# A change to a kernel

A Trainium2 kernel in raw Bass. Each change is traced through the code before it is run; then its result is given, and at the end why.

## The inputs

The reference program's inputs, by name, type and shape:

~~~text
L0_attn_x: float32 [4, 2048, 512]
L0_attn_W_kv_down: float32 [512, 128]
L0_attn_W_k_up: float32 [128, 512]
L0_attn_W_v_up: float32 [128, 512]
L0_attn_W_q: float32 [512, 512]
L0_attn_W_q_rope: float32 [512, 32]
L0_attn_W_k_rope: float32 [128, 32]
L0_attn_W_o: float32 [512, 512]
L0_ffn_W_r: float32 [512, 512]
L0_ffn_W_k: float32 [512, 512]
L0_ffn_W_v: float32 [512, 512]
L0_ffn_mu_r: float32 [512]
L0_ffn_mu_k: float32 [512]
L0_c: float32 [4, 512]
L0_wmod: float32 [512, 3072]
~~~

## The kernel

This version passes the check below. Parts that the changes do not touch are left out, as marked.

~~~python
from contextlib import ExitStack
import concourse.bass as bass
from concourse import mybir
F32 = mybir.dt.float32
F32R = mybir.dt.float32r
BF16 = mybir.dt.bfloat16
ALU = mybir.AluOpType
ACT = mybir.ActivationFunctionType
AX_X = mybir.AxisListType.X
P = 128
NB, T, D = 4, 2048, 512
NH, HD, DR = 16, 32, 32
DC = 128
CH = 512
NCH = NB * T // CH
TCH = T // CH
NC = D // P
TB = CH // P
GH = P // HD
NG = NH // GH
NU = NG * NB
SCALE = (HD + DR) ** -0.5
# ... lines 23 to 26 left out
def waits(eng, *pairs):
    pairs = [(sem, v if isinstance(v, int) else eng.snap(v)) for sem, v in pairs]
    for sem, v in pairs:
        eng.wait_ge(sem, v)
def wait_alone(eng, sem, value, mark):
    eng.wait_ge(sem, value)
    eng.sem_inc(mark, 1)
def three_pass(mm, out, stat, mov, first=True, last=True):
    mm(out, stat[0], mov[0], start=first, stop=False)
    mm(out, stat[1], mov[0], start=False, stop=False)
    return mm(out, stat[0], mov[1], start=False, stop=last)
def setup(nc, keep, dram, scratch, prj):
    with ExitStack() as ctx:
        sb = lambda n, s, d: ctx.enter_context(nc.sbuf_tensor("mod_" + n, s, d))
        sem = lambda n: ctx.enter_context(nc.semaphore("mod_" + n))
# ... lines 42 to 47 left out
        ps_col = ctx.enter_context(nc.psum_tensor("mod_ps_col", [P, 4, NC, NB], F32))
        ps_row = ctx.enter_context(nc.psum_tensor("mod_ps_row", [NB, 6, D], F32))
        c_in, w_in = sem("c_in"), [sem(f"w_in{part}") for part in range(6)]
        e_done, v_chain, s_ready = sem("e_done"), sem("v_chain"), sem("s_ready")
        col_ready, row_ready, gate_ready, gate_stored = sem("col_ready"), sem("row_ready"), sem("gate_ready"), sem("gate_stored")
        fill, filled, rows_ready = sem("fill"), sem("filled"), sem("rows_ready")
# ... lines 54 to 56 left out
        def _(sp):
            for c in range(NC):
                sp.dma_start(c_t[:, c, :], dram["c"][:, c * P:(c + 1) * P].rearrange("b p -> p b"), allow_slow_non_contiguous=True).then_inc(c_in, 16)
            for part in COLUMN_PARTS + GATE_PARTS:
                cols = slice(part * D, (part + 1) * D)
                sp.dma_start(wmod[:, :, cols], dram["wmod"].rearrange("(c p) n -> p c n", p=P)[:, :, cols]).then_inc(w_in[part], 16)
# ... lines 63 to 74 left out
        def _(pool):
            pool.memset(keep["ident_f"][:], 0.0).then_inc(fill, 1)
            pool.memset(keep["ident_b"][:], 0.0).then_inc(fill, 1)
            pool.memset(keep["mask_kq"][:], 0.0).then_inc(fill, 1)
            pool.memset(keep["mask_qk"][:], 0.0).then_inc(fill, 1)
            pool.wait_ge(fill, 4)
            for name in ("ident_f", "ident_b"):
                pool.affine_select(out=keep[name][:], in_=keep[name][:], compare_op=ALU.not_equal, fill=1.0,
                                   base=0, pattern=[[-1, P]], channel_multiplier=1).then_inc(filled, 1)
            pool.affine_select(out=keep["mask_kq"][:], in_=keep["mask_kq"][:], compare_op=ALU.is_ge, fill=MASKED,
                               base=0, pattern=[[1, P]], channel_multiplier=-1).then_inc(filled, 1)
            pool.affine_select(out=keep["mask_qk"][:], in_=keep["mask_qk"][:], compare_op=ALU.is_ge, fill=MASKED,
                               base=CH - P, pattern=[[-1, CH]], channel_multiplier=1).then_inc(filled, 1)
        @block.vector
        def _(dve):
# ... lines 90 to 94 left out
            dve.memset(keep["minus_half"][:], -0.5)
            dve.memset(keep["ones32"][:], 1.0)
            link(dve.memset(keep["carry_flag"][:], 1.0))
            for n in range(0, NCH, TCH):
                dve.memset(keep["carry_flag"][:, n:n + 1], 0.0)
            dve.wait_ge(e_done, 1)
            link(dve.tensor_scalar(e_t[:], e_t[:], 1.0, None, ALU.add))
            link(dve.reciprocal(e_t[:], e_t[:]))
            dve.tensor_tensor(s_t[:], c_t[:], e_t[:], ALU.mult).then_inc(s_ready, 1)
            for i, part in enumerate(COLUMN_PARTS):
                dve.wait_ge(row_ready, i + 1)
                dve.tensor_copy(rows[:, i, :], ps_row[:, part, :]).then_inc(rows_ready, 1)
            dve.wait_ge(col_ready, 4)
            for i, plus in enumerate((0.0, 1.0, 0.0, 1.0)):
                for b in range(NB):
                    dve.tensor_scalar(keep["mod"][:, i, :, b * TCH:(b + 1) * TCH],
                                      ps_col[:, i, :, b:b + 1].broadcast_to([P, NC, TCH]), plus, None, ALU.add)
# ... lines 112 to 115 left out
            link(dve.tensor_scalar(graw[:], graw[:], 0.0, 2.0, ALU.is_ge, ALU.mult))
            link(dve.tensor_scalar(graw[:], graw[:], -1.0, None, ALU.add))
            dve.scalar_tensor_tensor(out=gate[:], in0=gabs[:], scalar=0.25, in1=graw[:],
                                     op0=ALU.max, op1=ALU.mult).then_inc(gate_ready, 1)
            for i, (raw, (hi, lo)) in enumerate(prj["weights"]):
# ... lines 121 to 123 left out
        def _(pe):
            pe.wait_ge(s_ready, 1)
            for part in COLUMN_PARTS + GATE_PARTS:
                pe.wait_ge(w_in[part], 16)
                for c in range(NC):
                    mm = pe.matmul(ps_row[:, part, :], s_t[:, c, :], wmod[:, c, part * D:(part + 1) * D],
                                   start=(c == 0), stop=(c == NC - 1))
                mm.then_inc(row_ready, 1)
            pe.wait_ge(filled, 4)
            for i in range(4):
                pe.wait_ge(rows_ready, i + 1)
                for c in range(NC):
                    mm = pe.transpose(ps_col[:, i, c, :], rows[:, i, c * P:(c + 1) * P], keep["ident_f"][0:NB, 0:NB])
                mm.then_inc(col_ready, 1)
# ... lines 138 to 156 left out
def projection_buffers(nc, ctx):
    sb = lambda n, s, d: ctx.enter_context(nc.sbuf_tensor("prj_" + n, s, d))
# ... lines 159 to 166 left out
def projection(nc, keep, dram, scratch, prj):
    with ExitStack() as ctx:
        sb = lambda n, s, d: ctx.enter_context(nc.sbuf_tensor("prj_" + n, s, d))
        sem = lambda n: ctx.enter_context(nc.semaphore("prj_" + n))
# ... lines 171 to 186 left out
        ps_t = ctx.enter_context(nc.psum_tensor("prj_ps_t", [P, NC, CH], F32))
        ps = ctx.enter_context(nc.psum_tensor("prj_ps_proj", [P, 4, CH], F32))
# ... lines 189 to 197 left out
        IDX = {g: i for i, g in enumerate(GRP)}
        USES = [len(range(s, NGRP, 4)) for s in range(4)]
        HI = {g: i + 1 for i, g in enumerate(g for g in GRP if g not in ("qr", "kr") and g[0] != "v")}
# ... lines 201 to 208 left out
        sp_mark, dve_mark = sem("sp_mark"), sem("dve_mark")
        block = ctx.enter_context(nc.Block())
        @block.sync
        def _(sp):
# ... lines 213 to 219 left out
            def body(n, load_x, load_tab):
                if load_x:
                    wait_alone(sp, xn_ready, TB * (n + 1) + TB, sp_mark)
                    sp.dma_start(x_sb[:], x_v[n + 2]).then_inc(x_in, 16)
                wait_alone(sp, hi_ready, len(HI) * n + HI["q3"], sp_mark)
                sp.dma_start(to["q_hi"][n], as_f32(q[0][:])).then_inc(st_q, 16)
                wait_alone(sp, *was_taken("q3", n), sp_mark)
                wait_alone(sp, *was_taken("q2", n), sp_mark)
                wait_alone(sp, *was_taken("q1", n), sp_mark)
                wait_alone(sp, *was_taken("q0", n), sp_mark)
                sp.dma_start(to["q_lo"][n], as_f32(q[1][:])).then_inc(st_q, 16)
                wait_alone(sp, rot_hi, 2 * n + 2, sp_mark)
# ... lines 232 to 235 left out
                wait_alone(sp, rot_lo, 2 * n + 2, sp_mark)
                for j in range(2):
                    sp.dma_start(to_r[1][j][n], as_f32(rot[1][:, j, None, :]).broadcast_to([DR, NG, CH])).then_inc(st_r, 16)
                wait_alone(sp, hi_ready, len(HI) * n + HI["k3"], sp_mark)
                sp.dma_start(to["k_hi"][n], as_f32(k[0][:])).then_inc(st_k, 16)
                for g in ("k3", "k2", "k1", "k0"):
                    wait_alone(sp, *was_taken(g, n), sp_mark)
                sp.dma_start(to["k_lo"][n], as_f32(k[1][:])).then_inc(st_k, 16)
                for g in ("v0", "v1", "v2", "v3"):
                    wait_alone(sp, *was_taken(g, n), sp_mark)
# ... lines 246 to 253 left out
        def _(dve):
            for t in taken:
                dve.sem_inc(t, 1)
            def layernorm(n):
# ... lines 258 to 260 left out
                wait_alone(dve, bn_done, TB * n + TB, dve_mark)
# ... lines 262 to 264 left out
                dve.tensor_scalar(veps[:], mv[:, :, 1], EPS, None, ALU.add).then_inc(veps_done, 1)
# ... lines 266 to 272 left out
            def modulate(n, reuse):
                for c in range(NC):
# ... lines 275 to 277 left out
                    dve.tensor_scalar(h_f[:, c, :], ps_t[:, c, :], keep["mod"][:, 1, c, bass.ds(n, 1)],
                                      keep["mod"][:, 0, c, bass.ds(n, 1)], ALU.mult, ALU.add).then_inc(hf_ready, 1)
            def rotate(g, j, n, reuse):
# ... lines 281 to 290 left out
                dve.tensor_tensor(rot_f[:, j, :], rot_a[:, j, :], rot_b[:, j, :], ALU.add).then_inc(rot_sum, 1)
# ... lines 292 to 297 left out
            def body(n, nxt, reuse):
# ... lines 299 to 301 left out
                if nxt:
# ... lines 303 to 306 left out
                if nxt:
# ... lines 308 to 312 left out
                if nxt:
# ... lines 314 to 325 left out
        def _(act):
# ... lines 327 to 347 left out
            def body(n, nxt):
# ... lines 349 to 360 left out
                for c in range(NC):
                    if nxt:
# ... lines 363 to 372 left out
        def _(pool):
            def inv_std(n):
                pool.wait_ge(veps_done, n + 1)
                pool.tensor_tensor(rstd[:], veps[:], keep["minus_half"][:], ALU.pow).then_inc(rstd_done, 1)
# ... lines 377 to 383 left out
            def body(n, nxt):
                if nxt:
# ... lines 386 to 388 left out
                if nxt:
# ... lines 390 to 396 left out
        def _(pe):
            mm = pe.matmul
            def transposes(n, reuse):
# ... lines 400 to 402 left out
                for c in range(NC):
                    for m in range(TB):
                        last = pe.transpose(ps_t[:, c, m * P:(m + 1) * P], xn[:, m, c * P:(c + 1) * P], keep["ident_f"][:])
                    last.then_inc(t_ready, 1)
            def over_channels(g, w, lo_col, width, n):
                pe.wait_ge(*bank_free(g, n))
                for c in range(NC):
                    if IDX[g] == 0:
                        pe.wait_ge(hlo_ready, NC * n + c + 1)
                    last = three_pass(mm, ps[0:width, IDX[g] % 4, :],
                                      [a[:, c, lo_col:lo_col + width] for a in w], [a[:, c, :] for a in h],
                                      first=(c == 0), last=(c == NC - 1))
                last.then_inc(grp_ready, 1)
            def from_latent(g, stat, mov, width, n):
                pe.wait_ge(*bank_free(g, n))
                three_pass(mm, ps[0:width, IDX[g] % 4, :], stat, mov).then_inc(grp_ready, 1)
            def body(n, nxt):
# ... lines 420 to 422 left out
                over_channels("qr", w_qr, 0, 2 * DR, n)
                product_q(0)
                pe.wait_ge(*was_taken("c", n))
                from_latent("kr", [a[:] for a in w_kr], [a[:] for a in ckv], 2 * DR, n)
                product_q(1)
                product_k(0)
                product_q(2)
                product_k(1)
                if nxt:
                    transposes(n + 1, True)
                product_q(3)
                product_k(2)
                product_k(3)
                for m in range(TB):
                    from_latent(f"v{m}", [a[:, m * P:(m + 1) * P] for a in ckv], [a[:, 1, :] for a in w_up], P, n)
            transposes(0, False)
            with pe.Fori(0, NCH - 1) as n:
                body(n, True)
            body(NCH - 1, False)
STEPS = [TB * (j + 1) for j in range(TCH)]
FIRST = [sum(STEPS[:j]) for j in range(TCH)]
NSTEP = sum(STEPS)
RING = 5
SBANKS = 2
MSLOTS = 2
KR = HD + DR
SHARE_OF = ("TTTT", "GGGTGGGG", "GGGTGGGTGGGG", "GGGTGGGTGGGTGGGG")
def step_width(s):
    j = max(j for j in range(TCH) if FIRST[j] <= s)
    return CH - max(0, s - FIRST[j] - TB * j) * P
def sum_shares():
    out = []
    for j, owners in enumerate(SHARE_OF):
        mine = [i for i, o in enumerate(owners) if o == "G"]
# ... lines 457 to 485 stand in the diff
        sb = lambda n, s, d: ctx.enter_context(nc.sbuf_tensor("att_" + n, s, d))
        sem = lambda n: ctx.enter_context(nc.semaphore("att_" + n))
        k_a = sb("k_a", [P, GH, T], F32R)
        k_b = sb("k_b", [2 * HD + 1, GH, T], F32R)
        q_a = [sb(f"q_a{j}", [P, GH, CH], F32R) for j in range(TCH)]
        q_b = [sb(f"q_b{j}", [2 * HD + 1, GH, CH], F32R) for j in range(TCH)]
        v = sb("v", [P, TCH, TB, P], F32)
        probs = [sb(f"probs{i}", [P, GH, CH], F32) for i in range(RING)]
        k_next = sb("k_next", [P, GH, CH], F32R)
        sum_g = sb("sum_g", [P, GH, CH], F32)
        piece_max = sb("piece_max", [P, TCH, GH * TB, TCH], F32)
        row_max = sb("row_max", [P, TCH, GH * TB], F32)
        neg_max = sb("neg_max", [GH * TB, TCH, P], F32R)
        o_raw, rden, o_sb = (sb(n, [P, CH], F32) for n in ("o_raw", "rden", "o_sb"))
        ps_s = [ctx.enter_context(nc.psum_tensor(f"att_ps_s{i}", [P, CH], F32)) for i in range(SBANKS)]
        ps_o = ctx.enter_context(nc.psum_tensor("att_ps_o", [P, CH], F32))
        ps_d = ctx.enter_context(nc.psum_tensor("att_ps_d", [P, CH], F32))
        ps_m = ctx.enter_context(nc.psum_tensor("att_ps_m", [P, MSLOTS, 2, CH], F32))
        q_in = [sem(f"q_in{j}") for j in range(TCH)]
        k_in = [sem(f"k_in{j}") for j in range(TCH)]
        v_in = [sem(f"v_in{j}") for j in range(TCH)]
        m_in = [sem(f"m_in{j}") for j in range(TCH)]
        scores_ready = sem("scores_ready")
        probs_ready = sem("probs_ready")
        pv_done = sem("pv_done")
        sum_added = sem("sum_added")
        o_copied = sem("o_copied")
        den_ready = sem("den_ready")
        rden_ready = sem("rden_ready")
        kn_in = sem("kn_in")
        o_ready = sem("o_ready")
        o_stored = sem("o_stored")
# ... lines 518 to 523 stand in the diff
                 + [(1, "turn")])
        NPIECE = len(ORDER)
        assert NSTEP % RING == 0
        NAHEAD = len(AHEAD)
# ... lines 528 to 533 stand in the diff
        def denominators_ready(u, j):
            if j not in CLOSED:
                return pv_done, NSTEP * u + FIRST[j] + STEPS[j] + RING
            return den_ready, len(CLOSED) * u + CLOSED.index(j) + 2
        DEN_AT = {min(FIRST[j] + STEPS[j] + 1, NSTEP): j for j in range(TCH)}
        STEP_OF = [(j, i) for j in range(TCH) for i in range(STEPS[j])]
        def kept_items(s, nxt):
            return [it for it in PLAN[s] if nxt or not for_next(it)]
        def turned(u, j):
# ... lines 543 to 549 stand in the diff
            heads = {a: scratch[a].rearrange("n (h r) t -> n r h t", h=GH) for a in ("q_hi", "q_lo", "k_hi", "k_lo")}
            def rotary(a, i):
                return scratch[a][i][:, None, :].broadcast_to([DR, GH, CH])
            def load_q(u, j):
                i = TCH * u + j
                for row, src in ((0, heads["q_hi"][i]), (HD, rotary("qr_hi", i)),
                                 (2 * HD, heads["q_hi"][i]), (3 * HD, rotary("qr_hi", i))):
                    sp.dma_start(as_f32(q_a[j][row:row + HD, :, :]), src).then_inc(q_in[j], 16)
                for row, src in ((0, heads["q_lo"][i]), (HD, rotary("qr_lo", i))):
                    sp.dma_start(as_f32(q_b[j][row:row + HD, :, :]), src).then_inc(q_in[j], 16)
            def load_keys(dst, i, done):
                for odd in range(2):
                    hi_at, lo_at = (KR, 0) if odd else (0, KR)
                    for row, src in ((hi_at, heads["k_hi"][i]), (hi_at + HD, rotary("kr_hi", i)),
                                     (lo_at, heads["k_lo"][i]), (lo_at + HD, rotary("kr_lo", i))):
                        sp.dma_start(as_f32(dst[row:row + HD, odd::2, :]), src[:, odd::2, :]).then_inc(done, 16)
            def load_k(u, j):
                i = TCH * u + j
                load_keys(k_a[:, :, j * CH:(j + 1) * CH], i, k_in[j])
                for row, src in ((0, heads["k_hi"][i]), (HD, rotary("kr_hi", i))):
                    sp.dma_start(as_f32(k_b[row:row + HD, :, j * CH:(j + 1) * CH]), src).then_inc(k_in[j], 16)
            def load_k_next(u):
                load_keys(k_next[:], TCH * u, kn_in)
            def load_v(u, j):
                sp.dma_start(v[:, j, :, :], scratch["v"][TCH * u + j]).then_inc(v_in[j], 16)
            def place_max(u, j):
                wait_alone(sp, piece_taken, turned(u, j), sp_mark)
                sp.dma_start(as_f32(q_b[j][2 * HD:2 * HD + 1, :, :]).rearrange("o h (r t) -> o (h r) t", t=P),
                             as_f32(neg_max[:, j, :])).then_inc(m_in[j], 16)
            def store_o(u, j):
                wait_alone(sp, o_ready, TCH * u + j + 2, sp_mark)
                sp.dma_start(scratch["o"][TCH * u + j], o_sb[:]).then_inc(o_stored, 16)
            def body(u, nxt):
                if nxt:
                    load_k_next(u + 1)
                for j in range(TCH - 1):
                    if j >= 1:
                        place_max(u, j + 1)
                    if nxt:
                        wait_alone(sp, scores_ready, GH * (NSTEP * u + FIRST[j] + STEPS[j]), sp_mark)
# ... lines 590 to 601 stand in the diff
                if nxt:
                    place_max(u + 1, 1)
            load_k_next(0)
            for j in range(TCH):
                load_q(0, j)
                load_k(0, j)
                load_v(0, j)
            place_max(0, 0)
            place_max(0, 1)
            with sp.Fori(0, NU - 1) as u:
                body(u, True)
            body(NU - 1, False)
            sp.wait_ge(o_stored, 16 * NU * TCH + 1)
        @block.scalar
        def _(act):
            act.sem_inc(probs_ready, SBANKS)
            act.sem_inc(o_copied, 1)
            def exponentials(u, j, i):
                s = FIRST[j] + i
                c0 = max(0, i - TB * j) * P
                old = (s - RING) % NSTEP
                for hh in range(GH):
                    act.wait_ge(scores_ready, GH * (NSTEP * u + s) + hh + 1)
                    if hh == 0:
                        need = [(pv_done, NSTEP * u + s + 1)]
                        if SHARE_OF[STEP_OF[old][0]][STEP_OF[old][1]] != "T":
                            need.append((sum_added, summed(u if s >= RING else u - 1, *STEP_OF[old])))
                        waits(act, *need)
                    act.activation(probs[s % RING][:, hh, c0:CH], ps_s[(GH * s + hh) % SBANKS][:, c0:CH], ACT.Exp,
                                   scale=SCALE).then_inc(probs_ready, 1)
            def take_output(u, j):
                act.wait_ge(pv_done, NSTEP * u + FIRST[j] + STEPS[j] + RING)
                act.wait_ge(o_ready, TCH * u + j + 1)
                act.copy(o_raw[:], ps_o[:]).then_inc(o_copied, 1)
            def body(u):
                for j in range(TCH):
                    for i in range(STEPS[j]):
# ... lines 639 to 645 left out
        def _(dve):
# ... lines 647 to 649 left out
            def maxima(u, items, place):
                for n, item in enumerate(items):
                    j, seq, slot = item[0], NPIECE * u + place + n, (place + n) % MSLOTS
                    if item[-1] == j:
                        wait_alone(dve, piece_ready, seq + 1, dve_mark)
                    else:
                        dve.wait_ge(piece_ready, seq + 1)
                    if item[1] == "turn":
                        dve.tensor_scalar(neg_max[:, j, :], ps_m[0:GH * TB, slot, 0, 0:P], -1.0, None,
                                          ALU.mult).then_inc(piece_taken, 1)
                        continue
                    _, hp, r, kc = item
                    if kc < j:
                        first = 2 * hp * TB + r
                        dve.tensor_reduce(piece_max[:, j, first:first + TB + 1:TB, kc], ps_m[:, slot, :, :], AX_X,
                                          ALU.max).then_inc(piece_taken, 1)
                    else:
                        width = (r + 1) * P
                        for odd in range(2):
                            at = (2 * hp + odd) * TB + r
                            last = dve.tensor_tensor_reduce(ps_m[:, slot, odd, 0:width], ps_m[:, slot, odd, 0:width],
                                                            keep["mask_qk"][:, CH - width:CH], 1.0, MASKED, ALU.add, ALU.max,
                                                            piece_max[:, j, at, kc:kc + 1])
                        last.then_inc(piece_taken, 1)
                    if item == max_pieces(j)[-1]:
                        dve.wait_ge(piece_taken, seq + 1)
                        dve.tensor_reduce(row_max[:, j, :], piece_max[:, j, :, 0:j + 1], AX_X, ALU.max).then_inc(max_ready, 1)
            def invert(u, j, r):
                if r == 0:
                    waits(dve, denominators_ready(u, j), (o_ready, TCH * u + j + 1))
                dve.reciprocal(rden[:, r * P:(r + 1) * P], ps_d[:, r * P:(r + 1) * P]).then_inc(rden_ready, 1)
            def normalise(u, j):
                waits(dve, (rden_ready, TB * (TCH * u + j + 2)), (o_copied, TCH * u + j + 2), (o_stored, 16 * (TCH * u + j) + 1))
                dve.tensor_tensor(o_sb[:], o_raw[:], rden[:], ALU.mult).then_inc(o_ready, 1)
            def body(u, nxt):
                place = NAHEAD
                extras = {s: [] for s in range(NSTEP + 1)}
                for s, j in DEN_AT.items():
                    for r in range(TB):
                        extras[min(s + 1 + r // 2, NSTEP)].append(lambda j=j, r=r: invert(u, j, r))
                    extras[min(s + 2, NSTEP)].append(lambda j=j: normalise(u, j))
                for s in range(NSTEP + 1):
                    items, extra = kept_items(s, nxt), extras[s]
                    for n in range(len(extra) + 1):
                        part = items[len(items) * n // (len(extra) + 1):len(items) * (n + 1) // (len(extra) + 1)]
                        if s == NSTEP:
                            part = items if n == 0 else []
                        maxima(u, part, place)
                        place += len(part)
                        if n < len(extra):
                            extra[n]()
            maxima(0, AHEAD, 0)
            with dve.Fori(0, NU - 1) as u:
                body(u, True)
            body(NU - 1, False)
        @block.gpsimd
        def _(pool):
# ... lines 707 to 724 stand in the diff
        def _(pe):
            mm = pe.matmul
            pe.sem_inc(pv_done, RING)
            def loads(u):
                return 6 * 16 * (u + 1)
            def key_loads(u):
                return 10 * 16 * (u + 1)
            def maximum(unit, item, place, u):
                j, slot = item[0], place % MSLOTS
                if place >= MSLOTS:
                    used = place - MSLOTS
                    if NAHEAD <= place < NAHEAD + MSLOTS:
                        used = max(used, max(p for p in range(NAHEAD, NAHEAD + NPIECE) if p % MSLOTS == slot) - NPIECE)
                    pe.wait_ge(piece_taken, NPIECE * unit + used + 1)
                if item[1] == "turn":
                    pe.wait_ge(max_ready, TCH * u + j + 1)
                    pe.transpose(ps_m[0:GH * TB, slot, 0, 0:P], row_max[:, j, :], keep["ident_f"][:]).then_inc(piece_ready, 1)
                    return
                _, hp, r, kc = item
                if hp == 0 and r == 0:
                    if kc == 0:
                        pe.wait_ge(q_in[j], loads(u))
                    if for_next(item) and kc == 0:
                        pe.wait_ge(kn_in, 8 * 16 * (u + 1))
                    else:
                        pe.wait_ge(k_in[kc], key_loads(u))
                width = CH if kc < j else (r + 1) * P
                for odd in range(2):
                    hh, rows = 2 * hp + odd, slice(KR * odd, KR * odd + KR)
# ... lines 754 to 783 stand in the diff
                              start=start, stop=stop, skip_group_check=True)
                return last
            ones = lambda hh: keep["ones32"][:]
# ... lines 787 to 798 stand in the diff
                    if first:
                        pe.wait_ge(rden_ready, TB * (TCH * u + j + 1))
                    last = over_keys(ps_d, ones, probs[s % RING], start=first,
                                     stop=(j not in CLOSED and i == STEPS[j] - 1), c0=c0)
                last.then_inc(pv_done, 1)
            def close_denominators(u, j):
                if "T" not in SHARE_OF[j]:
                    pe.wait_ge(rden_ready, TB * (TCH * u + j + 1))
                pe.wait_ge(sum_added, summed(u, j, SHARE_OF[j].rindex("G")))
                last = over_keys(ps_d, ones, sum_g, start=("T" not in SHARE_OF[j]), stop=True)
                last.then_inc(den_ready, 1)
            def body(u, nxt):
                place = NAHEAD
# ... lines 812 to 826 stand in the diff
            for place, item in enumerate(AHEAD):
                maximum(0, item, place, 0)
            pe.wait_ge(ones_ready, 1)
            with pe.Fori(0, NU - 1) as u:
                body(u, True)
            body(NU - 1, False)
def feedforward(nc, keep, dram, scratch, out):
    with ExitStack() as ctx:
        sb = lambda n, s, d: ctx.enter_context(nc.sbuf_tensor("ffn_" + n, s, d))
        sem = lambda n: ctx.enter_context(nc.semaphore("ffn_" + n))
        pair = lambda n, s: (sb(n + "_hi", s, F32R), sb(n + "_lo", s, F32R))
        w_o, w_r, w_k, w_v = (pair(n, [P, NC, D]) for n in ("w_o", "w_r", "w_k", "w_v"))
        mu = sb("mu", [P, 2, NC], F32)
        gate = sb("gate", [P, NB, 2, D], F32)
        att_f = sb("att_f", [P, NG, CH], F32)
        att = pair("att", [P, NG, CH])
        x_sb = sb("x_sb", [P, TB, D], F32)
        x1 = sb("x1", [P, TB, D], F32)
        x1_kept = sb("x1_kept", [P, TB, D], F32)
        stats = sb("stats", [P, TB, 6], F32)
        mv = sb("mv", [P, TB, 2], F32)
        veps = sb("veps", [P, TB], F32)
        rstd = sb("rstd", [P, TB], F32)
        h2 = sb("h2", [P, NC, 1 + CH], F32)
        diff = sb("diff", [P, NC, CH], F32)
        mix_f = sb("mix_f", [P, 2, 2, CH], F32)
        mix_r, mix_k = pair("mix_r", [P, NC, CH]), pair("mix_k", [P, NC, CH])
        gate_r = sb("gate_r", [P, TB, D], F32)
        relu = sb("relu", [P, 2, CH], F32)
        act_f = sb("act_f", [P, 2, CH], F32)
        ps_t = ctx.enter_context(nc.psum_tensor("ffn_ps_t2", [P, NC, CH], F32))
        ps = ctx.enter_context(nc.psum_tensor("ffn_ps_ffn", [P, 4, CH], F32))
        xn = diff
        w_raw = (diff, x1, x1_kept, gate_r)
# ... lines 861 to 875 left out
        IDX = {g: i for i, g in enumerate(GRP)}
# ... lines 877 to 888 left out
        dve_mark, pool_mark, sp_mark = sem("dve_mark"), sem("pool_mark"), sem("sp_mark")
        block = ctx.enter_context(nc.Block())
        @block.sync
        def _(sp):
# ... lines 893 to 911 left out
            def body(n, ahead):
                if ahead:
                    wait_alone(sp, att_lo, NG * (n + 2), sp_mark)
                    sp.dma_start(att_f[:], att_v[n + 2]).then_inc(att_in, 16)
                    wait_alone(sp, x1_ready, TB * (n + 2), sp_mark)
                    sp.dma_start(x_sb[:], x_v[n + 2]).then_inc(x_in, 16)
                wait_alone(sp, y_ready, TB * n + TB + 1, sp_mark)
# ... lines 919 to 925 left out
        def _(dve):
# ... lines 927 to 940 left out
            def layernorm(n):
# ... lines 942 to 944 left out
                wait_alone(dve, bn_done, TB * n + TB, dve_mark)
# ... lines 946 to 948 left out
                dve.tensor_scalar(veps[:], mv[:, :, 1], EPS, None, ALU.add).then_inc(veps_done, 1)
# ... lines 950 to 954 left out
            def carry(n, reuse):
# ... lines 956 to 958 left out
                dve.tensor_scalar(h2[:, :, 0:1], h2[:, :, CH:CH + 1], keep["carry_flag"][:, bass.ds(n, 1)], None,
                                  ALU.mult).then_inc(carry_ready, 1)
                dve.wait_ge(carry_ready, n + 2)
            def modulate(n, c):
                dve.wait_ge(t_ready, NC * n + c + 1)
                dve.tensor_scalar(h2[:, c, 1:1 + CH], ps_t[:, c, :], keep["mod"][:, 3, c, bass.ds(n, 1)],
                                  keep["mod"][:, 2, c, bass.ds(n, 1)], ALU.mult, ALU.add).then_inc(h2_ready, 1)
# ... lines 966 to 970 left out
            def mix(n, c, j):
# ... lines 972 to 975 left out
                dve.scalar_tensor_tensor(out=mix_f[:, c % 2, j, :], in0=diff[:, c, :], scalar=mu[:, j, c:c + 1],
                                         in1=h2[:, c, 0:CH], op0=ALU.mult, op1=ALU.add).then_inc(mix_ready[j], 1)
# ... lines 978 to 1009 left out
            def body(n, nxt):
                if nxt:
                    attention_out(n + 1)
                    layernorm(n + 1)
                for m in range(NC):
                    key_relu(n, m)
                    if m == 1 and nxt:
                        normalise(n + 1)
                if nxt:
# ... lines 1019 to 1038 left out
        def _(act):
# ... lines 1040 to 1057 left out
            def body(n, nxt, after):
# ... lines 1059 to 1069 left out
                if nxt:
                    mix_high(n + 1, 0)
                    if after:
# ... lines 1073 to 1078 left out
            for i, w in enumerate((w_r, w_k, w_v)):
# ... lines 1080 to 1090 left out
        def _(pool):
# ... lines 1092 to 1095 left out
            def residual(n):
                for m in range(TB):
                    pool.wait_ge(x_in, 16 * n + 16)
                    pool.wait_ge(*o_taken(m, n))
                    pool.tensor_tensor(x1[:, m, :], x1[:, m, :], x_sb[:, m, :], ALU.add).then_inc(x1_ready, 1)
            def inv_std(n):
                pool.wait_ge(veps_done, n + 1)
                pool.tensor_tensor(rstd[:], veps[:], keep["minus_half"][:], ALU.pow).then_inc(rstd_done, 1)
            def body(n, nxt, after):
                b = n // TCH
                for m in range(TB):
                    wait_alone(pool, *was_taken(f"r{m}", n), pool_mark)
                    pool.tensor_tensor(gate_r[:, m, :], gate_r[:, m, :],
                                       gate[:, bass.ds(b, 1), 1, :].rearrange("p o d -> p (o d)"), ALU.mult).then_inc(gate_ready, 1)
                if nxt:
# ... lines 1111 to 1115 left out
                for m in range(TB):
                    pool.wait_ge(*was_taken(f"v{m}", n))
                    pool.wait_ge(x1_copied, TB * n + m + 2)
                    pool.tensor_tensor(x1_kept[:, m, :], x1_kept[:, m, :], gate_r[:, m, :], ALU.add).then_inc(y_ready, 1)
                if after:
# ... lines 1121 to 1131 left out
        def _(pe):
            mm = pe.matmul
            def token_rows(g, act_pair, w, m, n, low_ready):
                pe.wait_ge(*bank_free(g, n))
                for c in range(NC):
                    if m == 0:
                        pe.wait_ge(low_ready, NC * n + c + 1)
                    last = three_pass(mm, ps[:, m, :], [a[:, c, m * P:(m + 1) * P] for a in act_pair],
                                      [a[:, c, :] for a in w], first=(c == 0), last=(c == NC - 1))
                last.then_inc(grp_ready, 1)
            def attention_out(n, reuse):
                pe.wait_ge(att_lo, NG * n + NG)
                for m in range(TB):
                    if reuse:
                        pe.wait_ge(*bank_free(f"o{m}", n - 1))
                    for c in range(NG):
                        last = three_pass(mm, ps[:, m, :], [a[:, c, m * P:(m + 1) * P] for a in att],
                                          [a[:, c, :] for a in w_o], first=(c == 0), last=(c == NG - 1))
                    last.then_inc(grp_ready, 1)
            def transposes(n, reuse):
# ... lines 1152 to 1154 left out
                for c in range(NC):
                    for m in range(TB):
                        last = pe.transpose(ps_t[:, c, m * P:(m + 1) * P], xn[:, m, c * P:(c + 1) * P], keep["ident_f"][:])
                    last.then_inc(t_ready, 1)
            def keys(m, n):
                pe.wait_ge(*bank_free(f"k{m}", n))
                for c in range(NC):
                    last = three_pass(mm, ps[:, m, :], [a[:, c, m * P:(m + 1) * P] for a in w_k],
                                      [a[:, c, :] for a in mix_k], first=(c == 0), last=(c == NC - 1))
                last.then_inc(grp_ready, 1)
            def body(n, nxt):
                for m in range(TB):
                    token_rows(f"r{m}", mix_r, w_r, m, n, mix_lo[0])
                if nxt:
                    attention_out(n + 1, True)
                pe.wait_ge(mix_lo[1], NC * (n + 1))
                for m in range(NC):
                    keys(m, n)
                if nxt:
# ... lines 1174 to 1176 left out
            for i in (1, 2, 3):
# ... lines 1178 to 1183 left out
                for c in range(NC):
                    for m in range(NC):
                        last = pe.transpose(ps_t[:, c, m * P:(m + 1) * P], w_raw[i][:, m, c * P:(c + 1) * P], keep["ident_f"][:])
                    last.then_inc(w_turned, 1)
# ... lines 1188 to 1200 left out
def adaln_block(nc, dram, out):
# ... lines 1202 to 1209 left out
    with ExitStack() as ctx:
        sb = lambda n, s, d: ctx.enter_context(nc.sbuf_tensor(n, s, d))
        keep = {
            "ident_f": sb("ident_f", [P, P], F32), "ident_b": sb("ident_b", [P, P], BF16),
            "mask_kq": sb("mask_kq", [P, P], BF16), "mask_qk": sb("mask_qk", [P, CH], F32),
            "ones32": sb("ones32", [P, HD], F32), "minus_half": sb("minus_half", [P, TB], F32),
# ... lines 1216 to 1218 left out
        with ExitStack() as first:
            prj = projection_buffers(nc, first)
            setup(nc, keep, dram, scratch, prj)
            projection(nc, keep, dram, scratch, prj)
        attention(nc, keep, scratch)
        feedforward(nc, keep, dram, scratch, out)
# ... lines 1225 to 1230 left out
def kernel(**inputs):
# ... lines 1232 to 1237 left out
    for short, name in _INS.items():
# ... lines 1239 to 1248 left out
~~~

## The check

Each version is built for the chip and then run in the instruction-level simulator with its race detector on. The run must end, and the outputs must be finite and agree with the reference within bounds. A version can fail by a data race, a semaphore race, a deadlock, NaN or inf, wrong values, a read of memory that it has not written, or a refusal by the build. The simulator fills memory that was never written with NaN and refuses most reads of bytes that still belong to an earlier tile.

## Change 1, to the kernel above

~~~diff
--- before.py
+++ after.py
@@ -457,29 +457,43 @@
         if mine:
             out += [(j, (mine[0], mine[1]))] + [(j, (i,)) for i in mine[2:]]
     return out
+def key_tile(j, i):
+    return i ^ TB if j == TCH - 1 and i < 2 * TB else i
 def max_pieces(j):
     return [(j, hp, r, kc) for kc in range(j + 1) for hp in range(GH // 2) for r in range(TB)]
 def for_next(item):
-    return item[0] < 2 or (item[0] == 2 and item[-1] == 0)
+    return item[0] < 2 or (item[0] == 2 and item[-1] in (0, 1))
+def cost(item):
+    return 5 if item[-1] < item[0] else 3 + item[2]
 def room(s):
     if s == NSTEP:
-        return CH // 2
-    return step_width(s) * (2 if any(s - FIRST[j] in (2, 3) for j in range(1, TCH)) else 5) // 5
+        return 6
+    left = 13 * step_width(s) // CH + 1
+    for j in range(TCH - 1):
+        left -= {1: 8, 2: 15}.get(s - FIRST[j + 1] - 1, 0)
+    return max(left, 0)
 def max_schedule():
     plan = {s: [] for s in range(NSTEP + 1)}
     pieces = [max_pieces(j) for j in range(TCH)]
     own = [it for it in pieces[2] if not for_next(it)] + pieces[3]
-    ahead = pieces[0] + [it for it in pieces[2] if for_next(it)] + pieces[1]
-    for items, steps in ((own, range(1, 22)), (ahead, range(23, NSTEP + 1))):
-        seen, done = 0, 0
+    ahead = pieces[0] + [it for it in pieces[2] if for_next(it) and it[-1] == 0] + pieces[1] \
+        + [it for it in pieces[2] if for_next(it) and it[-1] == 1]
+    for items, steps in ((own, range(0, 22)), (ahead, range(23, NSTEP + 1))):
+        seen, done, spent = 0, 0, 0
         for s in steps:
             seen += room(s)
-            upto = len(items) * seen // sum(map(room, steps))
-            plan[s] += items[done:upto]
-            done = upto
+            share = sum(map(cost, items)) * seen / sum(map(room, steps))
+            while done < len(items) and spent + cost(items[done]) / 2 <= share:
+                spent += cost(items[done])
+                plan[s].append(items[done])
+                done += 1
+        assert done == len(items)
     for j in range(TCH):
         last = max(s for s in plan if pieces[j][-1] in plan[s])
-        plan[min(last + 1, NSTEP)].append((j, "turn"))
+        if j == TCH - 1:
+            plan[last + 2].insert(0, (j, "turn"))
+        else:
+            plan[last + 1].append((j, "turn"))
     return plan
 def attention(nc, keep, scratch):
     with ExitStack() as ctx:
@@ -518,6 +532,7 @@
         piece_ready, piece_taken = sem("piece_ready"), sem("piece_taken")
         max_ready = sem("max_ready")
         ones_ready = sem("ones_ready")
+        cleared = sem("cleared")
         PLAN = max_schedule()
         ORDER = [item for s in range(NSTEP + 1) for item in PLAN[s]]
         AHEAD = (max_pieces(0) + [(0, "turn")] + max_pieces(1) + [it for it in max_pieces(2) if for_next(it)]
@@ -528,6 +543,8 @@
         SHARES = sum_shares()
         def heads_ready(u, s, hh):
             return GH * (NSTEP * u + s) + hh + 1 + SBANKS
+        def future_cleared(u, j, i):
+            return TB * (TCH * u + j) + i - TB * j + 1
         def summed(u, j, i):
             return len(SHARES) * (u + 1) + next(n for n, (jj, steps) in enumerate(SHARES) if jj == j and i in steps) + 1
         CLOSED = [j for j in range(TCH) if set(SHARE_OF[j]) != {"T"}]
@@ -543,7 +560,7 @@
             if isinstance(u, int) and u == 0 and j < 2:
                 return AHEAD.index((j, "turn")) + 1
             return NPIECE * (u - 1 if j < 2 else u) + NAHEAD + ORDER.index((j, "turn")) + 1
-        sp_mark, dve_mark = sem("sp_mark"), sem("dve_mark")
+        sp_mark, dve_mark, pool_mark = sem("sp_mark"), sem("dve_mark"), sem("pool_mark")
         block = ctx.enter_context(nc.Block())
         @block.sync
         def _(sp):
@@ -590,12 +607,13 @@
                         load_q(u + 1, j)
                     store_o(u, j)
                 if nxt:
-                    for j in range(TCH):
-                        wait_alone(sp, scores_ready, GH * (NSTEP * u + FIRST[TCH - 1] + TB * (j + 1)), sp_mark)
-                        load_k(u + 1, j)
-                        wait_alone(sp, pv_done, NSTEP * u + FIRST[TCH - 1] + TB * (j + 1) + RING, sp_mark)
-                        load_v(u + 1, j)
-                        if j == 1:
+                    for n in range(TCH):
+                        kc = key_tile(TCH - 1, TB * n) // TB
+                        wait_alone(sp, scores_ready, GH * (NSTEP * u + FIRST[TCH - 1] + TB * (n + 1)), sp_mark)
+                        load_k(u + 1, kc)
+                        wait_alone(sp, pv_done, NSTEP * u + FIRST[TCH - 1] + TB * (n + 1) + RING, sp_mark)
+                        load_v(u + 1, kc)
+                        if n == 1:
                             place_max(u + 1, 0)
                     load_q(u + 1, TCH - 1)
                 store_o(u, TCH - 1)
@@ -707,18 +725,31 @@
             pool.sem_inc(sum_added, len(SHARES))
             pool.sem_inc(den_ready, 1)
             pool.memset(as_f32(k_b[2 * HD:2 * HD + 1, :, :]), 1.0).then_inc(ones_ready, 1)
+            shares = {(j, steps[-1]): steps for j, steps in SHARES}
+            def clear_future(u, j, i):
+                at = probs[(FIRST[j] + i) % RING][:, :, (i - TB * j) * P:(i - TB * j + 1) * P]
+                pool.affine_select(out=at, in_=at, compare_op=ALU.is_ge, fill=0.0, base=0, pattern=[[0, GH], [1, P]],
+                                   channel_multiplier=-1).then_inc(cleared, 1)
             def body(u):
-                for j, steps in SHARES:
-                    s = FIRST[j] + steps[-1]
-                    c0 = CH - step_width(s)
-                    new = probs[s % RING][:, :, c0:CH]
-                    pool.wait_ge(probs_ready, heads_ready(u, s, GH - 1))
-                    if len(steps) == 2:
-                        pool.wait_ge(den_ready, len(CLOSED) * u + CLOSED.index(j) + 1)
-                        pool.tensor_tensor(sum_g[:], probs[(FIRST[j] + steps[0]) % RING][:], new, ALU.add).then_inc(sum_added, 1)
-                    else:
-                        pool.wait_ge(sum_added, summed(u, j, steps[0]) - 1)
-                        pool.tensor_tensor(sum_g[:, :, c0:CH], sum_g[:, :, c0:CH], new, ALU.add).then_inc(sum_added, 1)
+                for j in range(TCH):
+                    for i in range(STEPS[j]):
+                        s = FIRST[j] + i
+                        c0 = CH - step_width(s)
+                        new = probs[s % RING][:, :, c0:CH]
+                        steps = shares.get((j, i), ())
+                        if i < TB * j and steps:
+                            pool.wait_ge(probs_ready, heads_ready(u, s, GH - 1))
+                        if i >= TB * j:
+                            wait_alone(pool, probs_ready, heads_ready(u, s, GH - 1), pool_mark)
+                            clear_future(u, j, i)
+                            if steps:
+                                pool.wait_ge(cleared, future_cleared(u, j, i))
+                        if len(steps) == 2:
+                            pool.wait_ge(den_ready, len(CLOSED) * u + CLOSED.index(j) + 1)
+                            pool.tensor_tensor(sum_g[:], probs[(FIRST[j] + steps[0]) % RING][:], new, ALU.add).then_inc(sum_added, 1)
+                        elif steps:
+                            pool.wait_ge(sum_added, summed(u, j, i) - 1)
+                            pool.tensor_tensor(sum_g[:, :, c0:CH], sum_g[:, :, c0:CH], new, ALU.add).then_inc(sum_added, 1)
             with pool.Fori(0, NU) as u:
                 body(u)
         @block.tensor
@@ -754,30 +785,22 @@
                     keys = k_next[rows, hh, 0:width] if for_next(item) and kc == 0 else k_a[rows, hh, kc * CH:kc * CH + width]
                     last = mm(ps_m[:, slot, odd, 0:width], q_a[j][rows, hh, r * P:(r + 1) * P], keys, start=True, stop=True)
                 last.then_inc(piece_ready, 1)
-            def scores(u, j, i, hp):
+            def scores(u, j, i, hh):
                 s = FIRST[j] + i
                 c0 = max(0, i - TB * j) * P
-                diagonal = i >= TB * j
-                if i == 0 and hp == 0:
-                    pe.wait_ge(m_in[j], 16 * u + 16)
-                if i == TB * j and hp == 0:
-                    pe.wait_ge(k_in[j], key_loads(u))
-                for odd in range(2):
-                    hh = 2 * hp + odd
-                    at, bank = GH * s + hh, (GH * s + hh) % SBANKS
-                    used = at - SBANKS if at >= SBANKS else max(k for k in range(GH * NSTEP) if k % SBANKS == bank) - GH * NSTEP
-                    waits(pe, (probs_ready, GH * NSTEP * u + used + 1 + SBANKS))
-                    out = ps_s[bank]
-                    if diagonal and odd:
-                        mm(out[:, c0:c0 + P], keep["ident_b"][:], keep["mask_kq"][:], start=True, stop=False, skip_group_check=True)
-                    mm(out[:, c0:CH], k_a[:, hh, i * P:(i + 1) * P], q_a[j][:, hh, c0:CH], start=not (diagonal and odd), stop=False,
-                       skip_group_check=diagonal)
-                    last = mm(out[:, c0:CH], k_b[:, hh, i * P:(i + 1) * P], q_b[j][:, hh, c0:CH], start=False,
-                              stop=bool(odd) or not diagonal, skip_group_check=diagonal)
-                    if diagonal and not odd:
-                        last = mm(out[:, c0:c0 + P], keep["ident_b"][:], keep["mask_kq"][:], start=False, stop=True,
-                                  skip_group_check=True)
-                    last.then_inc(scores_ready, 1)
+                at, bank = GH * s + hh, (GH * s + hh) % SBANKS
+                used = at - SBANKS if at >= SBANKS else max(k for k in range(GH * NSTEP) if k % SBANKS == bank) - GH * NSTEP
+                need = [(probs_ready, GH * NSTEP * u + used + 1 + SBANKS)]
+                if i == 0 and hh == 0:
+                    need.append((m_in[j], 16 * u + 16))
+                if i == TB * j and hh == 0:
+                    need.append((k_in[j], key_loads(u)))
+                waits(pe, *need)
+                out = ps_s[bank]
+                keys = slice(key_tile(j, i) * P, (key_tile(j, i) + 1) * P)
+                mm(out[:, c0:CH], k_a[:, hh, keys], q_a[j][:, hh, c0:CH], start=True, stop=False)
+                last = mm(out[:, c0:CH], k_b[:, hh, keys], q_b[j][:, hh, c0:CH], start=False, stop=True)
+                last.then_inc(scores_ready, 1)
             def over_keys(out, stat, mov, start, stop, c0=0):
                 for hh in range(GH):
                     last = mm(out[hh * HD:(hh + 1) * HD, c0:CH], stat(hh), mov[:, hh, c0:CH],
@@ -787,12 +810,16 @@
             def weighted_values(u, j, i):
                 s = FIRST[j] + i
                 c0 = max(0, i - TB * j) * P
-                pe.wait_ge(probs_ready, heads_ready(u, s, GH - 1))
+                if i >= TB * j:
+                    pe.wait_ge(cleared, future_cleared(u, j, i))
+                else:
+                    pe.wait_ge(probs_ready, heads_ready(u, s, GH - 1))
                 if i == 0:
                     pe.wait_ge(o_copied, TCH * u + j + 1)
                 if i == TB * j:
                     pe.wait_ge(v_in[j], 16 * u + 16)
-                last = over_keys(ps_o, lambda hh: v[:, i // TB, i % TB, hh * HD:(hh + 1) * HD], probs[s % RING],
+                kc, kt = divmod(key_tile(j, i), TB)
+                last = over_keys(ps_o, lambda hh: v[:, kc, kt, hh * HD:(hh + 1) * HD], probs[s % RING],
                                  start=(i == 0), stop=(i == STEPS[j] - 1), c0=c0)
                 if SHARE_OF[j][i] == "T":
                     first = i == SHARE_OF[j].index("T")
@@ -812,15 +839,17 @@
                 before = None
                 for s in range(NSTEP + 1):
                     j, i = STEP_OF[s] if s < NSTEP else (TCH, 0)
-                    if s < NSTEP:
-                        scores(u, j, i, 0)
+                    parts = [lambda: scores(u, j, i, 0), lambda: scores(u, j, i, 1), lambda: scores(u, j, i, 2),
+                             lambda: scores(u, j, i, 3)] if s < NSTEP else [lambda: None]
                     if before:
-                        weighted_values(u, *before)
-                    if s < NSTEP:
-                        scores(u, j, i, 1)
-                    for it in kept_items(s, nxt):
-                        maximum(u, it, place, u + 1 if for_next(it) else u)
-                        place += 1
+                        parts.insert(2, lambda: weighted_values(u, *before))
+                    items = kept_items(s, nxt)
+                    after = {0: items[:1], 3: items[1:2], len(parts) - 1: items[2:]} if s < NSTEP else {len(parts) - 1: items}
+                    for n, part in enumerate(parts):
+                        part()
+                        for it in after.get(n, ()):
+                            maximum(u, it, place, u + 1 if for_next(it) else u)
+                            place += 1
                     if DEN_AT.get(s) in CLOSED:
                         close_denominators(u, DEN_AT[s])
                     before = (j, i)
~~~

### Trace

1. Hunks in order.
 - Schedule: adds `key_tile` (swaps key chunks 0 and 1 for j=3) and `cost`. Changes `for_next` (also j=2, kc=1), `room` and `max_schedule` (own pieces now over `range(0, 22)`, j=3 turn at `last + 2`).
 - New semaphores `cleared` and `pool_mark`, and helper `future_cleared`.
 - SP: next-unit K and V loads follow `key_tile` order.
 - Pool: `clear_future` zeroes future blocks of `probs`, and sums are folded into a walk over all steps.
 - PE `scores`: one head per call, no mask matmuls, banks `ps_s`.
 - PE `weighted_values`: waits on `cleared` for diagonal steps and indexes `v` by `key_tile`.
 - PE `body`: scores, values and maximum pieces are interleaved through `parts` and `after`.

2. Constants. NB, T and D give TCH=4, TB=4, P=128, GH=4. STEPS = 4, 8, 12, 16; FIRST = 0, 4, 12, 24; NSTEP = 40. Pieces per j are 8, 16, 24, 32. The next-unit items are 8+16+16 pieces and 2 turns = 42 = NAHEAD. Own items are 8 pieces for j=2 (kc=2), 32 for j=3, and 2 turns = 42. NPIECE = 84, even, so `place % MSLOTS` keeps its parity across units.

3. Own schedule, by hand. `room` for s=0..21: 14,10,7,4,14,14,6,0,14,10,7,4,14,14,6,0,14,14,14,14,14,10; sum 218. Own costs: 36 (j=2, kc=2) + 120 + 36 = 192.
 - At s=0 the share is 192·14/218 = 12.33. Costs 3, 4, 5, 6 are tested as 0+1.5, 3+2, 7+2.5 and 12+3=15. The first three fit, so `plan[0]` holds three items: r=0, 1, 2 of (2, 0, r, 2).
 - At s=4 the share is 43.2. The eight j=2 pieces are finished (36) and one j=3 piece is placed.
 - At s=5 the share is 55.5: three j=3 pieces, then turn 2 appended at the end.
 - The last j=3 piece has cost 6 and spent 186 before it, so it needs a share of 189. s=20 gives 183.2 and s=21 gives 192, so last = 21 and turn 3 goes first in `plan[23]`. `plan[22]` is empty.

4. Ahead schedule. Rooms for s=23..40 sum to 191 against a cost of 192. Pieces of j=1, kc=1 need spent 116+1.5, first met at s=33. SP loads chunk 1 of the next unit after step 27's scores, so does PE wait too early? `pe.wait_ge(k_in[kc], key_loads(u))` occurs at s=33. The load's earlier SP wait, `store_o(u, 2)`, needs DVE's normalise at 27. No cycle here.

5. `key_tile`. For j=3, i=0..3 gives tiles 4..7, i=4..7 gives 0..3, and 8..15 are unchanged. SP at n=0 takes `kc` = 1, n=1 takes 0, then 2 and 3, matching the score and value order. Chunk 1 was already waited for at j=1. Closed.

6. Pool clearing. Does Pool write `probs` while ACT or PE uses it? `wait_alone(pool, probs_ready, heads_ready(u, s, GH - 1), pool_mark)` precedes it, and PE waits `future_cleared`: 1 for j=0, i=0; 16 for j=3, i=15 of unit 0; 17 at the start of unit 1. ACT reuses the slot after `pv_done`, which follows that PE wait. The value q−k ≥ 0 keeps the causal half. Pool reads its own cleared block only after a wait on `cleared`, which the Trainium skill's GPSIMD page calls for where cores cross; here each partition stays on its own core anyway. The operand is SBUF only. Closed.

7. `scores`. The four heads alternate over two banks and each waits for `probs_ready` at used+1+SBANKS. The first matmul has start=True and the second stop=True on the same range, so the removed masks leave no open group. Closed.

8. PE `body`, the interleaving. At s=12, say, `before` is set, so `parts.insert(2, ...)` makes five parts and the keys of `after` are 0, 3, 4: all items are covered. At s=40 there are two parts, and key 1 takes everything. At s=0 the context line `before = None` means no insert, `parts` has four entries and `len(parts) - 1` is 3. The dictionary is then `{0: items[:1], 3: items[1:2], 3: items[2:]}`. In Python the later value for key 3 wins, so `items[1:2]` disappears. Does `items` have a second element at s=0? Step 3 gives three. PE therefore omits (2, 0, 1, 2), and `place` advances by two instead of three.

9. DVE side. Its `body` slices `items` into parts that cover all of them, so `maxima` expects all three. From here on PE's k-th item is one behind DVE's numbering. Slot and semaphore counts remain matched by place, so no unordered access follows at once; DVE just evaluates the wrong piece.

10. Turn 2, unit 0. PE reaches it after 7+4 = 11 items, at place 53, with `piece_ready` at 53. DVE's last j=2 piece is place 49 and needs 50, which is met. `max_ready` rises to 3, and PE's wait of 3 passes. DVE's own turn is place 54 and is fed by PE's next piece. The values are wrong but it proceeds.

11. Turn 3, unit 0. PE has issued 7 + 32 pieces + turn 2 = 40 items, places 42..81, so `piece_ready` = 82. At s=23 it runs turn 3 at place 82: `pe.wait_ge(max_ready, TCH * u + j + 1)` = 4. That fourth increment comes after DVE handles `max_pieces(3)[-1]`, at DVE place 42+8+32+1−1 = 82, after `piece_ready` ≥ 83. Only PE's turn 3 would raise it to 83. PE's other piece work comes later in its own queue, and the items of s=22 are empty. PE waits for DVE and DVE for PE.

12. Could something else report first? Scores from s=12 use a wrong maximum, giving finite exponentials at ordinary magnitudes. No output has been stored when the cycle closes, so wrong values cannot be compared. The cycle depends only on counts, not on timing, and is certain in the first unit. Forecast: the run stops with PE at `max_ready` and DVE at `piece_ready`, a deadlock.

Verdict before the run: it deadlocks (chance of passing: 3 in 100).

### Result

The version deadlocked.

~~~text
DeadlockException: Deadlock detected!
simulate(): machine quiescent with 8 timeline(s) still parked — deadlock:
  Core 0: DVE waits for PE, PE waits for DVE.
  The program has branches, so an instruction said to be still to come may never run.
  Core 0: DVE is stuck at I-3037 (EventSemaphore, just before kernel.py:688): att_piece_ready (Sem173) is 82 and must be >= 83. PE I-4042 (Matmult, kernel.py:786) adds 1 on each pass of its loop, and PE is stuck in that loop at I-4981; 123 more instructions would add to it.
  Core 0: PE is stuck at I-4981 (Matmult, kernel.py:772): att_max_ready (Sem175) is 3 and must be >= 4. DVE I-2843 (TensorReduce, kernel.py:694) adds 1 on each pass of its loop, and DVE is stuck in that loop at I-3037; 5 more instructions would add to it.
  Core 0: SP is stuck at I-1510 (EventSemaphore, just before kernel.py:594): att_piece_taken (Sem174) is 82 and must be >= 84. DVE I-8317 (ISA, kernel.py:688) adds 1 on each pass of its loop, and DVE is stuck in that loop at I-3037; 125 more instructions would add to it.
  Core 0: ACT is stuck at I-2266 (Activation, kernel.py:648): att_scores_ready (Sem163) is 93 and must be >= 94. PE I-4034 (Matmult, kernel.py:802) adds 1 on each pass of its loop, and PE is stuck in that loop at I-4981; 319 more instructions would add to it.
  Core 0: PL is stuck at I-3710 (EventSemaphore, just before kernel.py:731): att_probs_ready (Sem164) is 95 an
~~~

## Why change 1 failed

Another version passed the same check. Against the failing version:

~~~diff
--- before.py
+++ after.py
@@ -844,10 +844,10 @@
                     if before:
                         parts.insert(2, lambda: weighted_values(u, *before))
                     items = kept_items(s, nxt)
-                    after = {0: items[:1], 3: items[1:2], len(parts) - 1: items[2:]} if s < NSTEP else {len(parts) - 1: items}
+                    cut = [0, 1, 1, 2, 2] if s < NSTEP else [0, 0]
                     for n, part in enumerate(parts):
                         part()
-                        for it in after.get(n, ()):
+                        for it in items[cut[n]:cut[n + 1] if n + 1 < len(parts) else None]:
                             maximum(u, it, place, u + 1 if for_next(it) else u)
                             place += 1
                     if DEN_AT.get(s) in CLOSED:
~~~

The PE queue drops one maximum piece. At s=0 of a unit `before = None`, so `parts` has four entries and the dictionary `{0: items[:1], 3: items[1:2], len(parts) - 1: items[2:]}` holds key 3 twice. Python keeps the later value, so `items[1:2]` is lost. `plan[0]` holds three items, and (2, 0, 1, 2) is never issued. DVE still expects all of them.

PE's places therefore run one short. Before turn 3 it issues 7 + 32 pieces and turn 2, places 42 to 81, so `att_piece_ready` is 82. Turn 3 then waits for `max_ready` 4. That increment follows DVE's last j=3 piece, at DVE place 82, which needs `piece_ready` 83. Only PE's turn 3, behind its own wait, would supply it. The message shows these values: 82 against 83, 3 against 4. ACT at 93 fits PE having issued one head of s=23.

In the passing kernel `for it in kept_items(s, nxt)` issued every item, so `before = None` did no harm. The `cut` slices meet end to end, and `None` takes the rest with two, four or five parts, so no piece is lost: a cure. The rule, from the code: both queues must walk the same items.

A chip would hang too (not run); the Trainium skill's page on debugging hangs lists unsatisfiable semaphore waits as a cause.

The trace in hindsight. Step 8 decided it, by counting the parts at s=0 and seeing that key 3 occurs twice; steps 3 and 11 carried it to the counts in the message.

The recount agrees: rooms 218 and 191, costs 192 and 192, three items at s=0, last = 21, turn 3 first in `plan[23]`, PE places 42 to 81, DVE's last piece at 82.

The result settles that no other check fires before the cycle. Step 12's "finite exponentials at ordinary magnitudes" was a guess that the result does not test beyond showing that no NaN was reported. Steps 6 and 7, on the clearing and the score banks, are borne out only as far as the repaired version's pass goes.

To carry over. When a change spreads a shared work list over slots by a dictionary with a computed key, evaluate the keys for the first and last trips, where the number of slots differs, and check that every item is issued once on each queue that counts it.
